# A change to a kernel

A Trainium2 kernel in raw Bass. Each change is traced through the code before it is run; then its result is given, and at the end why.

## The inputs

From the reference program:

~~~python
kernel_name = 'mk_gnn_resnorm_d2_gnn_r8_903ce2'
~~~

The reference program's inputs, by name, type and shape:

~~~text
x: float32 [6250, 128]
src: int32 [106250]
dst: int32 [106250]
edge_attr_4: float32 [106250, 4]
edge_attr_8: float32 [106250, 8]
L0_gnn_w_ih: float32 [512, 128]
L0_gnn_w_hh: float32 [512, 128]
L0_gnn_b_ih: float32 [512]
L0_gnn_b_hh: float32 [512]
L0_gnn_w_lin: float32 [128, 128]
L0_gnn_b_lin: float32 [128]
L1_gnn_W_up_s: float32 [32, 32]
L1_gnn_W_up_v: float32 [32, 32]
L1_gnn_A1: float32 [8, 64]
L1_gnn_b1: float32 [64]
L1_gnn_A2: float32 [64, 64]
L1_gnn_b2: float32 [64]
L1_gnn_A3: float32 [64, 128]
L1_gnn_W_out_s: float32 [64, 32]
L1_gnn_W_out_v: float32 [64, 32]
~~~

## The kernel

This version passes the check below. Parts that the changes do not touch are left out, as marked.

~~~python
from contextlib import ExitStack
import numpy as np
import concourse.bass as bass
from concourse import mybir
F32 = mybir.dt.float32
F32R = mybir.dt.float32r
I32 = mybir.dt.int32
BF16 = mybir.dt.bfloat16
ALU = mybir.AluOpType
ACT = mybir.ActivationFunctionType
P = 128
NODES, DIM, HID = 6250, 128, 128
EDGES = 106250
STEPS = EDGES // NODES
MUL = 32
NODE_TILES = -(-NODES // P)
NODE_COLS = NODE_TILES * P
LAST_ROWS = NODES - (NODE_TILES - 1) * P
CHUNK = 512
CHUNKS = [(c, min(CHUNK, NODE_COLS - c)) for c in range(0, NODE_COLS, CHUNK)]
NCH = len(CHUNKS)
FOURS = [range(n, min(n + 4, NODE_TILES)) for n in range(0, NODE_TILES, 4)]
WORK = [(t, c) for t in range(1, STEPS) for c in range(NCH)]
AHEAD = 6
GATES = (0, 2, 1, 3)
SLOTS = 5
GROUP = 8
HALF = GROUP // 2
SUPER = 64
EDGE_TILES = -(-(-(-EDGES // P)) // SUPER) * SUPER
NGROUP = EDGE_TILES // GROUP
NHALF = 2 * NGROUP
QUAD = 64
ROUNDS = NODE_TILES
TURN = NODE_COLS
FAR = 1 << 24
MSG = 2 * P
RING = 4
# ... lines 39 to 41 left out
START = window_starts()
WINDOWS = [np.flatnonzero(START == g) for g in np.unique(START)]
NWIN = len(WINDOWS)
FIRST = {int(w[0]): i for i, w in enumerate(WINDOWS)}
LAST = {int(w[-1]): i for i, w in enumerate(WINDOWS)}
WINDOW_OF = {int(tile): i for i, w in enumerate(WINDOWS) for tile in w}
def build(nc, t):
    ctx = ExitStack()
    with ctx:
        def sb(name, shape, dt=F32, scope=ctx):
            return scope.enter_context(nc.sbuf_tensor(name, shape, dt))
        def ps(name, shape, dt=F32, scope=ctx):
            return scope.enter_context(nc.psum_tensor(name, shape, dt))
        def sem(name):
            return ctx.enter_context(nc.semaphore(name))
        x1 = sb("x1", [P, NODE_TILES, DIM])
        dst = sb("dst", [P, EDGE_TILES])
        rel = sb("rel", [P, EDGE_TILES])
# ... lines 60 to 65 left out
        ident = sb("ident", [P, P])
        eps = sb("eps", [P, 1])
# ... lines 68 to 72 left out
        w_out = sb("w_out", [P, MSG])
# ... lines 74 to 76 left out
        stats = sb("stats", [P, NODE_TILES, 6])
        moments = sb("moments", [P, NODE_TILES, 2])
        rstd = sb("rstd", [P, NODE_TILES])
        slot_cols = 4 * 4 * HID
        pool_cols = SLOTS * slot_cols + 2 * CHUNK
        shared = sb("shared", [P, NODE_COLS + pool_cols])
        acc = shared[:, 0:NODE_TILES * MSG].rearrange("p (n f) -> p n f", f=MSG)
        banks = [ps(f"bank{i}", [P, 512]) for i in range(8)]
        s_const = sem("s_const")
        s_wait = [sem(f"s_gather{i}") for i in range(SLOTS)]
        def flat_view(tile):
            return tile[:].rearrange("p a n -> p (a n)")
        def flat(tile, slot):
            return tile[:, slot].rearrange("p a n -> p (a n)")
        def root(act_e, c, s_mom, s_sqrt):
            tiles = slice(FOURS[c][0], FOURS[c][-1] + 1)
            act_e.wait_ge(s_mom, c + 1)
            act_e.activation(rstd[:, tiles], moments[:, tiles, 1], ACT.Sqrt, bias=eps[:]).then_inc(s_sqrt, 1)
        def normalise(dve, residual, s_sum, s_st, s_mom, s_sqrt, s_rstd, s_norm):
            def moments_of(c):
                dve.wait_ge(s_st, c + 1)
                for n in FOURS[c]:
                    last = dve.bn_aggr(moments[:, n, :], stats[:, n, :])
                last.then_inc(s_mom, 1)
            def invert(c):
                tiles = slice(FOURS[c][0], FOURS[c][-1] + 1)
                dve.wait_ge(s_sqrt, c + 1)
                dve.reciprocal(rstd[:, tiles], rstd[:, tiles]).then_inc(s_rstd, 1)
            def stats_of(c):
                dve.wait_ge(s_sum, c + 1)
                for n in FOURS[c]:
                    last = dve.bn_stats(stats[:, n, :], x1[:, n, :])
                last.then_inc(s_st, 1)
            def scale_rows(c):
                dve.wait_ge(s_rstd, c + 1)
                for n in FOURS[c]:
                    last = dve.tensor_scalar(x1[:, n, :], x1[:, n, :], moments[:, n, 0:1], rstd[:, n:n + 1],
                                             ALU.subtract, ALU.mult)
                last.then_inc(s_norm, 1)
# ... lines 116 to 127 left out
        with ExitStack() as scope:
# ... lines 129 to 180 left out
            with nc.Block() as block:
                @block.sync
                def _(sp):
                    sp.dma_start(seq_index[:], t["seq_index"]).then_inc(s_seq, 16)
                    sp.dma_start(w_ih, t["w_ih"]).then_inc(s_wts, 16)
                    for i in range(len(parts)):
                        sp.dma_start(x_t[:, part_cols(i)], t["x_t"][:, part_cols(i)]).then_inc(s_xt[i], 16)
                    for tile, name in ((ident[:], "ident"), (bias2[:], "bias2"), (w_hh, "w_hh"), (w_lin[:], "w_lin")):
                        sp.dma_start(tile, t[name]).then_inc(s_idx, 16)
                    for n in range(NODE_TILES):
                        sp.wait_ge(s_row[n % 2], n // 2 + 1)
                        sp.dma_start(t["gates"][n * P:(n + 1) * P, :], in_rows[:, n % 8, :]).then_inc(s_store[n % 8], 16)
                    sp.wait_ge(z_gate, 3 * NCH)
                    sp.dma_start(dst_int, t["dst"]).then_inc(s_const, 16)
                    sp.dma_start(base_row[:], t["base_row"]).then_inc(s_const, 16)
                    sp.dma_start(base_turn[:], t["base_turn"]).then_inc(s_const, 16)
                    small = [(tile[:], t[name]) for tile, name in (
                        (src_index, "src"), (w_up, "w_up"), (a1, "a1"), (a2, "a2"),
                        (a3, "a3"), (b12, "b12"), (w_out, "w_out"), (b_lin, "b_lin"), (iota, "iota"))]
                    large = [(x1[:, tiles[0]:tiles[-1] + 1, :].rearrange("p a d -> p (a d)"),
                              t["x_nodes"][:, tiles[0] * DIM:(tiles[-1] + 1) * DIM]) for tiles in FOURS]
                    large += [(attr[:, k, :], t["attr4"][:, k * EDGE_TILES:(k + 1) * EDGE_TILES]) for k in range(4)]
                    loads = small + large
                    for i, (tile, source) in enumerate(loads):
                        sp.wait_ge(s_act, 8 * (i + 1))
                        sp.dma_start(tile, source).then_inc(s_rest, 16)
                    sp.wait_ge(s_rest, 16 * len(loads))
                @block.gpsimd
                def _(pool):
                    pool.memset(ones[:], 1.0)
                    pool.memset(eps[:], 1e-5).then_inc(s_set, 1)
                    pool.wait_ge(s_set, 1)
                    pool.wait_ge(s_seq, 16)
                    for c, (c0, width) in enumerate(CHUNKS):
                        if c:
                            pool.wait_ge(s_in, c0 // P)
                        if c >= SLOTS:
                            pool.wait_ge(z_rows[c % SLOTS], rows_of(c - SLOTS))
                        for n in range(c0 // P, (c0 + width) // P):
                            pool.indirect_dma_start(
                                out=x1[:, n, :], out_offset=None, in_=t["x_rows"],
                                in_offset=bass.IndirectOffsetOnAxis(ap=seq_index[:, n * STEPS:n * STEPS + 1], axis=0),
                            ).then_inc(z_rows[c % SLOTS], 16)
                    for i in range(8):
                        pool.wait_ge(s_store[i], 16 * len(range(i, NODE_TILES, 8)))
                    for k, (step, c) in enumerate(WORK):
                        if k >= SLOTS:
                            pool.wait_ge(s_turned, k - SLOTS + 1)
                        c0, width = CHUNKS[c]
                        for j in range(width // P):
                            col = (c0 // P + j) * STEPS + step
                            pool.indirect_dma_start(
                                out=rows[:, k % SLOTS, j, :], out_offset=None, in_=t["gates"],
                                in_offset=bass.IndirectOffsetOnAxis(ap=seq_index[:, col:col + 1], axis=0),
                            ).then_inc(s_wait[k % SLOTS], 16)
# ... lines 236 to 401 left out
                def _(dve):
# ... lines 403 to 514 left out
                    for k, (step, c) in enumerate(WORK):
# ... lines 516 to 529 left out
                        dve.wait_ge(s_fc, k + 1)
                        dve.tensor_tensor(here, keep, added, ALU.add).then_inc(s_cell, 1)
                        if step >= 2 and besides:
                            besides.pop(0)()
# ... lines 534 to 543 left out
            with nc.Block() as block:
                @block.gpsimd
                def _(pool):
                    pool.memset(shared[:, 0:NODE_TILES * MSG], 0.0).then_inc(s_zero, 1)
                    pool.wait_ge(s_zero, 1)
                @block.tensor
                def _(pe):
# ... lines 551 to 558 left out
                    def turn_back(c):
# ... lines 560 to 567 left out
                        last.then_inc(s_back, 1)
                    def turn(c):
                        pe.wait_ge(s_norm, c + 1)
                        if c >= 2:
                            pe.wait_ge(s_x1c, c - 1)
                        for j, n in enumerate(FOURS[c]):
                            last = pe.transpose(banks[2 + c % 2][:, j * P:(j + 1) * P], x1[:, n, :], ident[:])
                        last.then_inc(s_x1t, 1)
                    def project(c):
                        pe.wait_ge(s_x1c, c + 1)
                        if c >= 2:
                            pe.wait_ge(s_up, c - 1)
                        for j, n in enumerate(FOURS[c]):
                            last = pe.matmul(banks[4 + c % 2][:, j * P:(j + 1) * P], x1t[:, c % 2, j, :], w_up[:],
                                             start=True, stop=True)
                        last.then_inc(s_upp, 1)
                    pe.matmul(banks[7][0:1, 0:1], count[:], ones[:], start=True, stop=True).then_inc(s_count, 1)
                    for c in range(len(FOURS) + 5):
                        if c < len(FOURS):
# ... lines 587 to 594 left out
                def _(dve):
                    def residual(c):
                        tiles = FOURS[c]
                        here = x1[:, tiles[0]:tiles[-1] + 1, :]
                        dve.wait_ge(s_back, c + 1)
                        dve.tensor_tensor(here, here, banks[6 + c % 2][:, 0:P * len(tiles)].rearrange(
                            "p (a d) -> p a d", d=P), ALU.add).then_inc(s_sum, 1)
                    dve.wait_ge(s_count, 1)
                    dve.tensor_scalar(missed[:], banks[7][0:1, 0:1], float(EDGES), float(ROUNDS - 1),
                                      ALU.is_lt, ALU.mult).then_inc(s_prep, 1)
                    dve.wait_ge(s_prep, 10)
                    dve.tensor_scalar(rounds_word[:], missed[:], 1.0, None, ALU.add).then_inc(s_prep, 1)
                    dve.wait_ge(s_prep, 11)
                    normalise(dve, residual, s_sum, s_st, s_mom, s_sqrt, s_rstd, s_norm)
                @block.scalar
                def _(act_e):
                    def copy_linear(c):
# ... lines 612 to 615 left out
                        act_e.activation(lin_t[:, c % 2, 0:width], banks[c % 2][:, 0:width], ACT.Identity,
                                         bias=b_lin[:]).then_inc(s_lin, 1)
                    def copy_turned(c):
                        width = P * len(FOURS[c])
# ... lines 620 to 622 left out
                        act_e.activation(flat(x1t, c % 2)[:, 0:width], banks[2 + c % 2][:, 0:width],
                                         ACT.Copy).then_inc(s_x1c, 1)
                    def copy_projected(c):
                        width = P * len(FOURS[c])
# ... lines 627 to 629 left out
                        act_e.activation(flat(up, c % 2)[:, 0:width], banks[4 + c % 2][:, 0:width], ACT.Copy,
                                         scale=float(1 / np.sqrt(np.float32(MUL)))).then_inc(s_up, 1)
                    for c in range(len(FOURS) + 5):
                        if c < len(FOURS):
# ... lines 634 to 641 left out
                def _(sp):
                    for c, tiles in enumerate(FOURS):
                        sp.wait_ge(s_up, c + 1)
                        sp.dma_start(t["table"][tiles[0] * P:(tiles[-1] + 1) * P, :].rearrange("(a p) d -> p a d", p=P),
                                     up[:, c % 2, 0:len(tiles), :]).then_inc(s_table[c % 2], 16)
                    for i in range(2):
                        sp.wait_ge(s_table[i], 16 * len(range(i, len(FOURS), 2)))
# ... lines 649 to 653 left out
        side = sb("side", [P, 2, HALF, 3, MUL])
        select = sb("select", [P, RING, HALF, P])
        wrap = sb("wrap", [P, EDGE_TILES])
        e_rel, e_turn = sem("e_rel"), sem("e_turn")
        e_feats = [sem("e_feats0"), sem("e_feats1")]
        e_gather = [sem(f"e_gather{i}") for i in range(4)]
        e_p1, e_h1, e_p2, e_h2, e_w, e_scaled = (sem(n) for n in ("e_p1", "e_h1", "e_p2", "e_h2", "e_w", "e_scaled"))
        e_sel, e_msg, e_half, e_acc = (sem(n) for n in ("e_sel", "e_msg", "e_half", "e_acc"))
        e_side, e_free, e_next = (sem(n) for n in ("e_side", "e_free", "e_next"))
        e_sems = [e_rel, e_turn, *e_feats, *e_gather, e_p1, e_h1, e_p2, e_h2, e_w, e_scaled,
                  e_sel, e_msg, e_half, e_acc, e_side, e_free, e_next]
        mlp_bank, weight_bank, scaled_bank, acc_bank = banks[0], banks[1:3], banks[3:5], banks[5:7]
        slot_bank = banks[7][:, 0:P].rearrange("p (j n) -> p j n", j=1)
        rounds = nc.values_load(rounds_word[0:1, 0:1], min_val=1, max_val=ROUNDS)
        with nc.Fori(0, rounds):
            with nc.Block() as block:
                @block.sync
                def _(sp):
                    for s in range(EDGE_TILES // SUPER):
                        if s >= 2:
                            sp.wait_ge(e_p1, GROUP * (s - 1))
                        sp.dma_start(feats[:, s % 2, :], t["attr8"][s]).then_inc(e_feats[s % 2], 16)
                @block.gpsimd
                def _(pool):
                    for hg in range(NHALF):
                        if hg >= 4:
                            pool.wait_ge(e_msg, hg - 3)
                        for j in range(HALF):
                            tile = hg * HALF + j
                            pool.indirect_dma_start(
                                out=sender[:, hg % 4, j, :], out_offset=None, in_=t["table"],
                                in_offset=bass.IndirectOffsetOnAxis(ap=src_index[:, tile:tile + 1], axis=0),
                            ).then_inc(e_gather[hg % 4], 16)
                @block.tensor
                def _(pe):
                    def mlp1(g):
                        if g >= NGROUP:
                            return
                        s, b = divmod(g, SUPER // GROUP)
                        if b == 0:
                            pe.wait_ge(e_feats[s % 2], 16 * (s // 2 + 1))
                        if g:
                            pe.wait_ge(e_h2, g)
                        pe.matmul(mlp_bank[:], a1[:, b * P:(b + 1) * P], feats[:, s % 2, :],
                                  start=True, stop=True).then_inc(e_p1, 1)
                    def mlp2(g):
                        if g >= NGROUP:
                            return
                        pe.wait_ge(e_h1, g + 1)
                        pe.matmul(mlp_bank[:], a2[:], h1[:, g % 2, :], start=True, stop=True).then_inc(e_p2, 1)
                    def mlp3(hg):
                        if hg >= NHALF:
                            return
                        g, half = divmod(hg, 2)
                        if half == 0:
                            pe.wait_ge(e_h2, g + 1)
                        if hg >= 2:
                            pe.wait_ge(e_scaled, 2 * (hg - 1))
                        for j in range(HALF):
                            channels = slice(64 * half, 64 * half + 64)
                            last = pe.matmul(weight_bank[hg % 2][:, j * P:(j + 1) * P],
                                             h2[channels, g % 2, j * P:(j + 1) * P],
                                             a3[channels, :], start=True, stop=True)
                        last.then_inc(e_w, 1)
                    def sum_receivers(hg):
                        if hg < 0:
                            return
                        pe.wait_ge(e_sel, hg + 1)
                        pe.wait_ge(e_msg, hg + 1)
                        for j in range(HALF):
                            tile = hg * HALF + j
                            i = WINDOW_OF[tile]
                            if tile in FIRST and i >= 2:
                                pe.wait_ge(e_acc, i - 1)
                            last = pe.matmul(acc_bank[i % 2][:, 0:MSG], select[:, hg % RING, j, :],
                                             msg[:, hg % RING, j].rearrange("p k u -> p (k u)"),
                                             start=(tile in FIRST), stop=(tile in LAST))
                        last.then_inc(e_half, 1)
                    for g in range(2):
                        mlp1(g)
                        mlp2(g)
                        mlp3(g)
                    for g in range(NGROUP):
                        mlp1(g + 2)
                        mlp3(2 * g + 2)
                        sum_receivers(2 * g - 1)
                        mlp2(g + 2)
                        mlp3(2 * g + 3)
                        sum_receivers(2 * g)
                    sum_receivers(NHALF - 1)
                @block.scalar
                def _(act_e):
                    def silu1(g):
                        if g >= NGROUP:
                            return
                        act_e.wait_ge(e_p1, g + 1)
                        if g >= 2:
                            act_e.wait_ge(e_p2, g - 1)
                        act_e.activation(h1[:, g % 2, :], mlp_bank[:], ACT.Silu, bias=b12[:, 0:1]).then_inc(e_h1, 1)
                    def silu2(g):
                        if g >= NGROUP:
                            return
                        act_e.wait_ge(e_p2, g + 1)
                        if g >= 2:
                            act_e.wait_ge(e_w, 2 * (g - 1))
                        act_e.activation(h2[:, g % 2, :], mlp_bank[:], ACT.Silu, bias=b12[:, 1:2]).then_inc(e_h2, 1)
                    def by_attributes(pair):
                        hg, i = divmod(pair, 2)
                        w = weight_bank[hg % 2][:].rearrange("p (j v r u) -> p j v r u", j=HALF, v=2, r=2)
                        wy = scaled_bank[i][:].rearrange("p (j v k u) -> p j v k u", j=2, v=2, k=4)
                        act_e.wait_ge(e_w, hg + 1)
                        if pair >= 2:
                            act_e.wait_ge(e_free, pair - 1)
                        for j in range(2):
                            tile = hg * HALF + 2 * i + j
                            for k in range(4):
                                last = act_e.activation(wy[:, j, :, k, :], w[:, 2 * i + j, :, min(k, 1), :], ACT.Copy,
                                                        scale=attr[:, k, tile:tile + 1])
                        last.then_inc(e_scaled, 1)
                    for g in range(2):
                        silu1(g)
                        silu2(g)
                    for g in range(NGROUP):
                        by_attributes(4 * g)
                        by_attributes(4 * g + 1)
                        silu1(g + 2)
                        by_attributes(4 * g + 2)
                        by_attributes(4 * g + 3)
                        silu2(g + 2)
                @block.vector
                def _(dve):
                    dve.tensor_copy(slot_bank[:, 0], iota[:]).then_inc(e_rel, 1)
                    dve.wait_ge(e_rel, 1)
                    def selections(hg):
                        if hg >= NHALF:
                            return
                        if hg >= RING:
                            dve.wait_ge(e_half, hg - RING + 1)
                        dve.tensor_tensor(select[:, hg % RING], slot_bank.to_broadcast([P, HALF, P]),
                                          rel[:, hg * HALF:(hg + 1) * HALF].rearrange("p (j n) -> p j n", n=1)
                                          .to_broadcast([P, HALF, P]), ALU.is_equal).then_inc(e_sel, 1)
                    def products(pair):
                        hg, i = divmod(pair, 2)
                        tiles = slice(2 * i, 2 * i + 2)
                        m, along = msg[:, hg % RING, tiles], side[:, hg % 2, tiles]
                        row = sender[:, hg % 4, tiles].rearrange("p j (k u) -> p j k u", k=4)
                        wy = scaled_bank[i][:].rearrange("p (j v k u) -> p j v k u", j=2, v=2, k=4)
                        dve.wait_ge(e_scaled, pair + 1)
                        dve.tensor_tensor(along, row[:, :, 1:4, :], wy[:, :, 1, 1:4, :], ALU.mult).then_inc(e_side, 1)
                        dve.tensor_tensor(m[:, :, 0:4], row[:, :, 0:1, :].to_broadcast([P, 2, 4, MUL]), wy[:, :, 0],
                                          ALU.mult)
                        dve.tensor_tensor(m[:, :, 4:7], row[:, :, 1:4, :], wy[:, :, 1, 0:1, :].to_broadcast([P, 2, 3, MUL]),
                                          ALU.mult).then_inc(e_free, 1)
                    def messages(hg):
                        dve.wait_ge(e_gather[hg % 4], 16 * HALF * (hg // 4 + 1))
                        products(2 * hg)
                        products(2 * hg + 1)
                        dve.wait_ge(e_side, 2 * hg + 2)
                        dve.tensor_reduce(msg[:, hg % RING, :, 7, :], side[:, hg % 2].rearrange("p j k u -> p j u k"),
                                          mybir.AxisListType.X, ALU.add).then_inc(e_msg, 1)
                    def add_window(i):
                        start = QUAD * int(START[WINDOWS[i][0]])
                        block, turn = divmod(start, P)
                        dve.wait_ge(e_half, int(WINDOWS[i][-1]) // HALF + 1)
                        if i:
                            dve.wait_ge(e_acc, i)
                        pieces = {0: [(0, P, 0)], 64: [(64, P, 0), (0, 64, 1)]}[turn]
                        for low, high, after in pieces:
                            here = acc[low:high, block + after, :]
                            last = dve.tensor_tensor(here, here, acc_bank[i % 2][low:high, 0:MSG], ALU.add)
                        last.then_inc(e_acc, 1)
                    selections(0)
                    done = 0
                    for hg in range(NHALF):
                        messages(hg)
                        selections(hg + 1)
                        while done < NWIN and WINDOWS[done][-1] < (hg - 1) * HALF:
                            add_window(done)
                            done += 1
                    for i in range(done, NWIN):
                        add_window(i)
                    dve.wait_ge(e_acc, NWIN)
            with nc.Block() as block:
                @block.sync
                def _(sp):
                    sums = shared[:, 0:NODE_TILES * MSG]
                    turned = t["turned"]
                    with sp.If(rounds > 1):
                        sp.dma_start(turned, sums).then_inc(e_turn, 16)
                        sp.wait_ge(e_turn, 16)
                        sp.dma_start(sums[:, 0:(NODE_TILES - 1) * MSG], turned[:, MSG:]).then_inc(e_turn, 16)
                        sp.dma_start(sums[:, (NODE_TILES - 1) * MSG:], turned[:, 0:MSG]).then_inc(e_turn, 16)
                        sp.wait_ge(e_turn, 48)
            with nc.Block() as block:
                @block.gpsimd
                def _(pool):
                    with pool.If(rounds > 1):
                        step = feats[:].rearrange("p s n -> p (s n)")[:, 0:EDGE_TILES]
                        pool.tensor_scalar(dst[:], dst[:], -float(P), None, ALU.add).then_inc(e_next, 1)
                        pool.wait_ge(e_next, 1)
                        pool.tensor_scalar(wrap[:], dst[:], 0.0, float(TURN), ALU.is_lt, ALU.mult).then_inc(e_next, 1)
                        pool.wait_ge(e_next, 2)
                        pool.tensor_tensor(dst[:], dst[:], wrap[:], ALU.add).then_inc(e_next, 1)
                        pool.wait_ge(e_next, 3)
                        pool.tensor_tensor(rel[:], dst[:], base_row[:], ALU.subtract).then_inc(e_next, 1)
                        pool.wait_ge(e_next, 4)
                        pool.tensor_scalar(wrap[:], rel[:], 0.0, None, ALU.is_ge).then_inc(e_next, 1)
                        pool.tensor_scalar(step, rel[:], float(P), None, ALU.is_lt).then_inc(e_next, 1)
                        pool.tensor_tensor(rel[:], rel[:], base_turn[:], ALU.add).then_inc(e_next, 1)
                        pool.wait_ge(e_next, 7)
                        pool.tensor_tensor(wrap[:], wrap[:], step, ALU.mult).then_inc(e_next, 1)
                        pool.wait_ge(e_next, 8)
                        pool.tensor_scalar(step, rel[:], float(P), -float(P), ALU.is_gt, ALU.mult).then_inc(e_next, 1)
                        pool.wait_ge(e_next, 9)
                        pool.tensor_tensor(rel[:], rel[:], step, ALU.add).then_inc(e_next, 1)
                        pool.wait_ge(e_next, 10)
                        pool.tensor_tensor(rel[:], rel[:], wrap[:], ALU.mult).then_inc(e_next, 1)
                        pool.wait_ge(e_next, 11)
                        pool.dma_reset(range(e_gather[0].num, e_gather[3].num + 1))
                        for s in e_sems:
                            pool.sem_clear(s)
        sums_t = sb("sums_t", [P, 2, 2, CHUNK])
        f_po, f_sum, f_mom, f_sqrt, f_rstd, f_norm, f_st, f_out, f_w, f_turn, f_low, f_high = (sem(n) for n in (
            "f_po", "f_sum", "f_mom", "f_sqrt", "f_rstd", "f_norm", "f_st", "f_out", "f_w", "f_turn", "f_low", "f_high"))
        scale = float(1 / np.sqrt(np.float32(2 * MUL))) / 10.0
        with nc.Block() as block:
            @block.tensor
            def _(pe):
                def turn(c):
                    if c >= 2:
                        pe.wait_ge(f_low, c - 1)
                        pe.wait_ge(f_high, c - 1)
                    for h in range(2):
                        for j, n in enumerate(FOURS[c]):
                            last = pe.transpose(banks[2 * (c % 2) + h][:, j * P:(j + 1) * P],
                                                acc[:, n, h * P:(h + 1) * P], ident[:])
                    last.then_inc(f_turn, 1)
                def project(c):
                    pe.wait_ge(f_low, c + 1)
                    pe.wait_ge(f_high, c + 1)
                    if c >= 2:
                        pe.wait_ge(f_sum, c - 1)
                    for j in range(len(FOURS[c])):
                        out, cols = banks[4 + c % 2][:, j * P:(j + 1) * P], slice(j * P, (j + 1) * P)
                        pe.matmul(out, sums_t[:, c % 2, 0, cols], w_out[:, 0:P], start=True, stop=False)
                        last = pe.matmul(out, sums_t[:, c % 2, 1, cols], w_out[:, P:2 * P], start=False, stop=True)
                    last.then_inc(f_po, 1)
                turn(0)
                pe.wait_ge(f_w, 1)
                for c in range(len(FOURS)):
                    if c + 1 < len(FOURS):
                        turn(c + 1)
                    project(c)
            @block.vector
            def _(dve):
                def copy_high(c):
                    width = P * len(FOURS[c])
                    dve.wait_ge(f_turn, c + 1)
                    if c >= 2:
                        dve.wait_ge(f_po, c - 1)
                    dve.tensor_copy(sums_t[:, c % 2, 1, 0:width], banks[2 * (c % 2) + 1][:, 0:width]).then_inc(f_high, 1)
                def residual(c):
                    tiles = FOURS[c]
                    here = x1[:, tiles[0]:tiles[-1] + 1, :].rearrange("p a d -> p (a d)")
                    if c + 1 < len(FOURS):
                        copy_high(c + 1)
                    dve.wait_ge(f_po, c + 1)
                    dve.scalar_tensor_tensor(here, banks[4 + c % 2][:, 0:P * len(tiles)], scale, here,
                                             ALU.mult, ALU.add).then_inc(f_sum, 1)
                view = w_out[3 * MUL:P, P:2 * P]
                dve.tensor_scalar(view, view, float(1 / np.sqrt(np.float32(3))), None, ALU.mult).then_inc(f_w, 1)
                copy_high(0)
                normalise(dve, residual, f_sum, f_st, f_mom, f_sqrt, f_rstd, f_norm)
            @block.scalar
            def _(act_e):
                def copy_low(c):
                    width = P * len(FOURS[c])
                    act_e.wait_ge(f_turn, c + 1)
                    if c >= 2:
                        act_e.wait_ge(f_po, c - 1)
                    act_e.activation(sums_t[:, c % 2, 0, 0:width], banks[2 * (c % 2)][:, 0:width],
                                     ACT.Copy).then_inc(f_low, 1)
                copy_low(0)
                for c in range(len(FOURS)):
                    if c + 1 < len(FOURS):
                        copy_low(c + 1)
                    root(act_e, c, f_mom, f_sqrt)
            @block.sync
            def _(sp):
                for c, tiles in enumerate(FOURS):
                    sp.wait_ge(f_norm, c + 1)
                    whole = [n for n in tiles if n < NODE_TILES - 1]
                    if whole:
                        sp.dma_start(t["out"][whole[0] * P:(whole[-1] + 1) * P, :].rearrange("(a p) d -> p a d", p=P),
                                     x1[:, whole[0]:whole[-1] + 1, :]).then_inc(f_out, 16)
                full = NODE_TILES - 1
                sp.dma_start(t["out"][full * P:NODES, :], x1[0:LAST_ROWS, full, :]).then_inc(f_out, 16)
                sp.wait_ge(f_out, 16 * (1 + -(-full // 4)))
def lay_out(i):
    a = {}
    pad = NODE_COLS - NODES
# ... lines 955 to 995 left out
        cols = slice(MUL + k, P, 3)
# ... lines 997 to 1004 left out
def kernel(**inputs):
# ... lines 1006 to 1009 left out
    t = {k: nc.dram_tensor(k + "_in", v.shape, mybir.dt.from_np(v.dtype), kind="ExternalInput").ap()
         for k, v in arrays.items()}
    t["table"] = nc.dram_tensor("table", (NODE_COLS, P), F32, kind="Internal").ap()
    t["gates"] = nc.dram_tensor("gates", (NODE_COLS, 4 * HID), F32, kind="Internal").ap()
    t["turned"] = nc.dram_tensor("turned", (P, NODE_TILES * MSG), F32, kind="Internal").ap()
    t["out"] = nc.dram_tensor("out", (NODES, DIM), F32, kind="ExternalOutput").ap()
# ... lines 1016 to 1019 left out
~~~

## The check

Each version is built for the chip and then run in the instruction-level simulator with its race detector on. The run must end, and the outputs must be finite and agree with the reference within bounds. A version can fail by a data race, a semaphore race, a deadlock, NaN or inf, wrong values, a read of memory that it has not written, or a refusal by the build. The simulator fills memory that was never written with NaN and refuses most reads of bytes that still belong to an earlier tile.

## Change 1, to the kernel above

~~~diff
--- before.py
+++ after.py
@@ -31,7 +31,7 @@
 NGROUP = EDGE_TILES // GROUP
 NHALF = 2 * NGROUP
 QUAD = 64
-ROUNDS = NODE_TILES
+ROUNDS = NODE_TILES + 1
 TURN = NODE_COLS
 FAR = 1 << 24
 MSG = 2 * P
@@ -45,6 +45,27 @@
 FIRST = {int(w[0]): i for i, w in enumerate(WINDOWS)}
 LAST = {int(w[-1]): i for i, w in enumerate(WINDOWS)}
 WINDOW_OF = {int(tile): i for i, w in enumerate(WINDOWS) for tile in w}
+COMPLETE = [sum(QUAD * int(START[w[0]]) < (n + 1) * P for w in WINDOWS) for n in range(NODE_TILES)]
+def added_by(hg):
+    return sum(int(w[-1]) < (hg - 1) * HALF for w in WINDOWS)
+def finish_groups():
+    groups = []
+    for n in range(NODE_TILES):
+        g = groups[-1] + 1 if groups else 1
+        while g <= NGROUP - 2 and added_by(2 * g - 1) < COMPLETE[n]:
+            g += 1
+        if g > NGROUP - 2:
+            break
+        groups.append(g)
+    return groups
+FINISH = finish_groups()
+TILE_AT = {g: n for n, g in enumerate(FINISH)}
+EARLY = len(FINISH)
+ROOT_AT = (80, NGROUP - 3)
+ROOT_END = [4 * (sum(g <= at - 2 for g in FINISH) // 4) for at in ROOT_AT]
+ROOTS = [range(a, b) for a, b in zip([0] + ROOT_END, ROOT_END + [NODE_TILES])]
+SCALE_AT = {2 * at + 3 + i // (1 + b): tiles[0] // 4 + i for b, (at, tiles) in enumerate(zip(ROOT_AT, ROOTS))
+            for i in range(len(tiles) // 4)}
 def build(nc, t):
     ctx = ExitStack()
     with ctx:
@@ -599,6 +620,8 @@
                         dve.wait_ge(s_back, c + 1)
                         dve.tensor_tensor(here, here, banks[6 + c % 2][:, 0:P * len(tiles)].rearrange(
                             "p (a d) -> p a d", d=P), ALU.add).then_inc(s_sum, 1)
+                    view = w_out[3 * MUL:P, P:2 * P]
+                    dve.tensor_scalar(view, view, float(1 / np.sqrt(np.float32(3))), None, ALU.mult)
                     dve.wait_ge(s_count, 1)
                     dve.tensor_scalar(missed[:], banks[7][0:1, 0:1], float(EDGES), float(ROUNDS - 1),
                                       ALU.is_lt, ALU.mult).then_inc(s_prep, 1)
@@ -654,16 +677,27 @@
         side = sb("side", [P, 2, HALF, 3, MUL])
         select = sb("select", [P, RING, HALF, P])
         wrap = sb("wrap", [P, EDGE_TILES])
+        late = NODE_TILES - EARLY
+        sums_t = sb("sums_t", [P, late, MSG])
+        y_low = shared[:, NODE_TILES * MSG:NODE_TILES * MSG + 36 * DIM].rearrange("p (n d) -> p n d", d=DIM)
+        y_high = sb("y_high", [P, NODE_TILES - 36, DIM])
         e_rel, e_turn = sem("e_rel"), sem("e_turn")
         e_feats = [sem("e_feats0"), sem("e_feats1")]
         e_gather = [sem(f"e_gather{i}") for i in range(4)]
         e_p1, e_h1, e_p2, e_h2, e_w, e_scaled = (sem(n) for n in ("e_p1", "e_h1", "e_p2", "e_h2", "e_w", "e_scaled"))
         e_sel, e_msg, e_half, e_acc = (sem(n) for n in ("e_sel", "e_msg", "e_half", "e_acc"))
         e_side, e_free, e_next = (sem(n) for n in ("e_side", "e_free", "e_next"))
+        f_turn, f_copy, f_proj, f_sum, f_st, f_mom = (sem(n) for n in (
+            "f_turn", "f_copy", "f_proj", "f_sum", "f_st", "f_mom"))
+        f_sqrt, f_rstd, f_norm, f_out = (sem(n) for n in ("f_sqrt", "f_rstd", "f_norm", "f_out"))
         e_sems = [e_rel, e_turn, *e_feats, *e_gather, e_p1, e_h1, e_p2, e_h2, e_w, e_scaled,
-                  e_sel, e_msg, e_half, e_acc, e_side, e_free, e_next]
+                  e_sel, e_msg, e_half, e_acc, e_side, e_free, e_next,
+                  f_turn, f_copy, f_proj, f_sum, f_st, f_mom, f_sqrt, f_rstd, f_norm, f_out]
         mlp_bank, weight_bank, scaled_bank, acc_bank = banks[0], banks[1:3], banks[3:5], banks[5:7]
         slot_bank = banks[7][:, 0:P].rearrange("p (j n) -> p j n", j=1)
+        scale = float(1 / np.sqrt(np.float32(2 * MUL))) / 10.0
+        def y_of(low, high):
+            return y_low[:, low:high] if high <= 36 else y_high[:, low - 36:high - 36]
         rounds = nc.values_load(rounds_word[0:1, 0:1], min_val=1, max_val=ROUNDS)
         with nc.Fori(0, rounds):
             with nc.Block() as block:
@@ -673,6 +707,15 @@
                         if s >= 2:
                             sp.wait_ge(e_p1, GROUP * (s - 1))
                         sp.dma_start(feats[:, s % 2, :], t["attr8"][s]).then_inc(e_feats[s % 2], 16)
+                    for c, tiles in enumerate(FOURS):
+                        sp.wait_ge(f_norm, c + 1)
+                        low, high = tiles[0], tiles[-1] + 1
+                        if high < NODE_TILES:
+                            sp.dma_start(t["out"][low * P:high * P, :].rearrange("(a p) d -> p a d", p=P),
+                                         y_of(low, high)).then_inc(f_out, 16)
+                        else:
+                            sp.dma_start(t["out"][low * P:NODES, :],
+                                         y_high[0:LAST_ROWS, low - 36, :]).then_inc(f_out, 16)
                 @block.gpsimd
                 def _(pool):
                     for hg in range(NHALF):
@@ -694,12 +737,16 @@
                             pe.wait_ge(e_feats[s % 2], 16 * (s // 2 + 1))
                         if g:
                             pe.wait_ge(e_h2, g)
+                        if g >= 3 and g - 3 in TILE_AT:
+                            pe.wait_ge(f_sum, TILE_AT[g - 3] + 1)
                         pe.matmul(mlp_bank[:], a1[:, b * P:(b + 1) * P], feats[:, s % 2, :],
                                   start=True, stop=True).then_inc(e_p1, 1)
                     def mlp2(g):
                         if g >= NGROUP:
                             return
                         pe.wait_ge(e_h1, g + 1)
+                        if g >= 2 and g - 2 in TILE_AT:
+                            pe.wait_ge(f_copy, TILE_AT[g - 2] + 1)
                         pe.matmul(mlp_bank[:], a2[:], h1[:, g % 2, :], start=True, stop=True).then_inc(e_p2, 1)
                     def mlp3(hg):
                         if hg >= NHALF:
@@ -729,6 +776,30 @@
                                              msg[:, hg % RING, j].rearrange("p k u -> p (k u)"),
                                              start=(tile in FIRST), stop=(tile in LAST))
                         last.then_inc(e_half, 1)
+                    def turn_sums(n, bank):
+                        pe.wait_ge(e_acc, COMPLETE[n])
+                        for h in range(2):
+                            last = pe.transpose(bank[:, h * P:(h + 1) * P], acc[:, n, h * P:(h + 1) * P], ident[:])
+                        last.then_inc(f_turn, 1)
+                    def project(n, bank, place):
+                        pe.wait_ge(f_copy, n + 1)
+                        pe.matmul(bank[:, 0:P], sums_t[:, place, 0:P], w_out[:, 0:P], start=True, stop=False)
+                        pe.matmul(bank[:, 0:P], sums_t[:, place, P:MSG], w_out[:, P:MSG],
+                                  start=False, stop=True).then_inc(f_proj, 1)
+                    def turn_beside(g):
+                        if g not in TILE_AT:
+                            return
+                        pe.wait_ge(e_h1, min(g + 3, NGROUP))
+                        if g + 3 > NGROUP:
+                            pe.wait_ge(e_h2, NGROUP)
+                        if TILE_AT[g]:
+                            pe.wait_ge(f_sum, TILE_AT[g])
+                        turn_sums(TILE_AT[g], mlp_bank)
+                    def project_beside(g):
+                        if g not in TILE_AT:
+                            return
+                        pe.wait_ge(e_h2, min(g + 3, NGROUP))
+                        project(TILE_AT[g], mlp_bank, 0)
                     for g in range(2):
                         mlp1(g)
                         mlp2(g)
@@ -736,11 +807,19 @@
                     for g in range(NGROUP):
                         mlp1(g + 2)
                         mlp3(2 * g + 2)
+                        turn_beside(g)
                         sum_receivers(2 * g - 1)
                         mlp2(g + 2)
                         mlp3(2 * g + 3)
+                        project_beside(g)
                         sum_receivers(2 * g)
                     sum_receivers(NHALF - 1)
+                    pe.wait_ge(e_scaled, 2 * NHALF)
+                    pe.wait_ge(f_sum, EARLY)
+                    for n in range(EARLY, NODE_TILES):
+                        turn_sums(n, banks[n - EARLY])
+                    for n in range(EARLY, NODE_TILES):
+                        project(n, banks[n - EARLY], n - EARLY)
                 @block.scalar
                 def _(act_e):
                     def silu1(g):
@@ -770,6 +849,11 @@
                                 last = act_e.activation(wy[:, j, :, k, :], w[:, 2 * i + j, :, min(k, 1), :], ACT.Copy,
                                                         scale=attr[:, k, tile:tile + 1])
                         last.then_inc(e_scaled, 1)
+                    def roots(batch):
+                        tiles = slice(ROOTS[batch][0], ROOTS[batch][-1] + 1)
+                        act_e.wait_ge(f_mom, ROOTS[batch][-1] + 1)
+                        act_e.activation(rstd[:, tiles], moments[:, tiles, 1], ACT.Sqrt,
+                                         bias=eps[:]).then_inc(f_sqrt, 1)
                     for g in range(2):
                         silu1(g)
                         silu2(g)
@@ -780,6 +864,9 @@
                         by_attributes(4 * g + 2)
                         by_attributes(4 * g + 3)
                         silu2(g + 2)
+                        if g in ROOT_AT:
+                            roots(ROOT_AT.index(g))
+                    roots(len(ROOT_AT))
                 @block.vector
                 def _(dve):
                     dve.tensor_copy(slot_bank[:, 0], iota[:]).then_inc(e_rel, 1)
@@ -822,22 +909,75 @@
                             here = acc[low:high, block + after, :]
                             last = dve.tensor_tensor(here, here, acc_bank[i % 2][low:high, 0:MSG], ALU.add)
                         last.then_inc(e_acc, 1)
+                    def copy_sums(n, bank, place):
+                        dve.wait_ge(f_turn, n + 1)
+                        dve.tensor_copy(sums_t[:, place], bank[:, 0:MSG]).then_inc(f_copy, 1)
+                    def residual(n, bank):
+                        dve.wait_ge(f_proj, n + 1)
+                        dve.scalar_tensor_tensor(y_of(n, n + 1)[:, 0], bank[:, 0:P], scale, x1[:, n, :],
+                                                 ALU.mult, ALU.add).then_inc(f_sum, 1)
+                    def stats_of(n):
+                        dve.wait_ge(f_sum, n + 1)
+                        dve.bn_stats(stats[:, n, :], y_of(n, n + 1)[:, 0]).then_inc(f_st, 1)
+                    def moments_of(n):
+                        dve.wait_ge(f_st, n + 1)
+                        dve.bn_aggr(moments[:, n, :], stats[:, n, :]).then_inc(f_mom, 1)
+                    def invert(batch):
+                        tiles = slice(ROOTS[batch][0], ROOTS[batch][-1] + 1)
+                        dve.wait_ge(f_sqrt, batch + 1)
+                        dve.reciprocal(rstd[:, tiles], rstd[:, tiles]).then_inc(f_rstd, 1)
+                    def scale_rows(c, batch):
+                        dve.wait_ge(f_rstd, batch + 1)
+                        for n in FOURS[c]:
+                            row = y_of(n, n + 1)[:, 0]
+                            last = dve.tensor_scalar(row, row, moments[:, n, 0:1], rstd[:, n:n + 1],
+                                                     ALU.subtract, ALU.mult)
+                        last.then_inc(f_norm, 1)
+                    def beside_first(g):
+                        if g in TILE_AT:
+                            copy_sums(TILE_AT[g], mlp_bank, 0)
+                        if g - 1 in TILE_AT:
+                            stats_of(TILE_AT[g - 1])
+                        if g - 1 in ROOT_AT:
+                            invert(ROOT_AT.index(g - 1))
+                    def beside_second(g):
+                        if g in TILE_AT:
+                            residual(TILE_AT[g], mlp_bank)
+                        if g - 1 in TILE_AT:
+                            moments_of(TILE_AT[g - 1])
                     selections(0)
                     done = 0
                     for hg in range(NHALF):
                         messages(hg)
+                        if hg % 2:
+                            beside_second(hg // 2)
+                        else:
+                            beside_first(hg // 2)
+                        if hg in SCALE_AT:
+                            scale_rows(SCALE_AT[hg], 0 if SCALE_AT[hg] in [n // 4 for n in ROOTS[0]] else 1)
                         selections(hg + 1)
                         while done < NWIN and WINDOWS[done][-1] < (hg - 1) * HALF:
                             add_window(done)
                             done += 1
                     for i in range(done, NWIN):
                         add_window(i)
-                    dve.wait_ge(e_acc, NWIN)
+                    for n in range(EARLY, NODE_TILES):
+                        copy_sums(n, banks[n - EARLY], n - EARLY)
+                    for n in range(EARLY, NODE_TILES):
+                        residual(n, banks[n - EARLY])
+                    for n in range(EARLY, NODE_TILES):
+                        stats_of(n)
+                    for n in range(EARLY, NODE_TILES):
+                        moments_of(n)
+                    invert(len(ROOT_AT))
+                    for c in range(ROOTS[-1][0] // 4, len(FOURS)):
+                        scale_rows(c, len(ROOT_AT))
             with nc.Block() as block:
                 @block.sync
                 def _(sp):
                     sums = shared[:, 0:NODE_TILES * MSG]
                     turned = t["turned"]
+                    sp.wait_ge(f_out, 16 * len(FOURS))
                     with sp.If(rounds > 1):
                         sp.dma_start(turned, sums).then_inc(e_turn, 16)
                         sp.wait_ge(e_turn, 16)
@@ -849,106 +989,33 @@
                 def _(pool):
                     with pool.If(rounds > 1):
                         step = feats[:].rearrange("p s n -> p (s n)")[:, 0:EDGE_TILES]
+                        pool.tensor_scalar(step, rel[:], 0.0, float(FAR), ALU.is_gt, ALU.mult).then_inc(e_next, 1)
+                        pool.wait_ge(e_next, 1)
+                        pool.tensor_tensor(dst[:], dst[:], step, ALU.add).then_inc(e_next, 1)
+                        pool.wait_ge(e_next, 2)
                         pool.tensor_scalar(dst[:], dst[:], -float(P), None, ALU.add).then_inc(e_next, 1)
-                        pool.wait_ge(e_next, 1)
+                        pool.wait_ge(e_next, 3)
                         pool.tensor_scalar(wrap[:], dst[:], 0.0, float(TURN), ALU.is_lt, ALU.mult).then_inc(e_next, 1)
-                        pool.wait_ge(e_next, 2)
+                        pool.wait_ge(e_next, 4)
                         pool.tensor_tensor(dst[:], dst[:], wrap[:], ALU.add).then_inc(e_next, 1)
-                        pool.wait_ge(e_next, 3)
+                        pool.wait_ge(e_next, 5)
                         pool.tensor_tensor(rel[:], dst[:], base_row[:], ALU.subtract).then_inc(e_next, 1)
-                        pool.wait_ge(e_next, 4)
+                        pool.wait_ge(e_next, 6)
                         pool.tensor_scalar(wrap[:], rel[:], 0.0, None, ALU.is_ge).then_inc(e_next, 1)
                         pool.tensor_scalar(step, rel[:], float(P), None, ALU.is_lt).then_inc(e_next, 1)
                         pool.tensor_tensor(rel[:], rel[:], base_turn[:], ALU.add).then_inc(e_next, 1)
-                        pool.wait_ge(e_next, 7)
+                        pool.wait_ge(e_next, 9)
                         pool.tensor_tensor(wrap[:], wrap[:], step, ALU.mult).then_inc(e_next, 1)
-                        pool.wait_ge(e_next, 8)
+                        pool.wait_ge(e_next, 10)
                         pool.tensor_scalar(step, rel[:], float(P), -float(P), ALU.is_gt, ALU.mult).then_inc(e_next, 1)
-                        pool.wait_ge(e_next, 9)
+                        pool.wait_ge(e_next, 11)
                         pool.tensor_tensor(rel[:], rel[:], step, ALU.add).then_inc(e_next, 1)
-                        pool.wait_ge(e_next, 10)
+                        pool.wait_ge(e_next, 12)
                         pool.tensor_tensor(rel[:], rel[:], wrap[:], ALU.mult).then_inc(e_next, 1)
-                        pool.wait_ge(e_next, 11)
+                        pool.wait_ge(e_next, 13)
                         pool.dma_reset(range(e_gather[0].num, e_gather[3].num + 1))
                         for s in e_sems:
                             pool.sem_clear(s)
-        sums_t = sb("sums_t", [P, 2, 2, CHUNK])
-        f_po, f_sum, f_mom, f_sqrt, f_rstd, f_norm, f_st, f_out, f_w, f_turn, f_low, f_high = (sem(n) for n in (
-            "f_po", "f_sum", "f_mom", "f_sqrt", "f_rstd", "f_norm", "f_st", "f_out", "f_w", "f_turn", "f_low", "f_high"))
-        scale = float(1 / np.sqrt(np.float32(2 * MUL))) / 10.0
-        with nc.Block() as block:
-            @block.tensor
-            def _(pe):
-                def turn(c):
-                    if c >= 2:
-                        pe.wait_ge(f_low, c - 1)
-                        pe.wait_ge(f_high, c - 1)
-                    for h in range(2):
-                        for j, n in enumerate(FOURS[c]):
-                            last = pe.transpose(banks[2 * (c % 2) + h][:, j * P:(j + 1) * P],
-                                                acc[:, n, h * P:(h + 1) * P], ident[:])
-                    last.then_inc(f_turn, 1)
-                def project(c):
-                    pe.wait_ge(f_low, c + 1)
-                    pe.wait_ge(f_high, c + 1)
-                    if c >= 2:
-                        pe.wait_ge(f_sum, c - 1)
-                    for j in range(len(FOURS[c])):
-                        out, cols = banks[4 + c % 2][:, j * P:(j + 1) * P], slice(j * P, (j + 1) * P)
-                        pe.matmul(out, sums_t[:, c % 2, 0, cols], w_out[:, 0:P], start=True, stop=False)
-                        last = pe.matmul(out, sums_t[:, c % 2, 1, cols], w_out[:, P:2 * P], start=False, stop=True)
-                    last.then_inc(f_po, 1)
-                turn(0)
-                pe.wait_ge(f_w, 1)
-                for c in range(len(FOURS)):
-                    if c + 1 < len(FOURS):
-                        turn(c + 1)
-                    project(c)
-            @block.vector
-            def _(dve):
-                def copy_high(c):
-                    width = P * len(FOURS[c])
-                    dve.wait_ge(f_turn, c + 1)
-                    if c >= 2:
-                        dve.wait_ge(f_po, c - 1)
-                    dve.tensor_copy(sums_t[:, c % 2, 1, 0:width], banks[2 * (c % 2) + 1][:, 0:width]).then_inc(f_high, 1)
-                def residual(c):
-                    tiles = FOURS[c]
-                    here = x1[:, tiles[0]:tiles[-1] + 1, :].rearrange("p a d -> p (a d)")
-                    if c + 1 < len(FOURS):
-                        copy_high(c + 1)
-                    dve.wait_ge(f_po, c + 1)
-                    dve.scalar_tensor_tensor(here, banks[4 + c % 2][:, 0:P * len(tiles)], scale, here,
-                                             ALU.mult, ALU.add).then_inc(f_sum, 1)
-                view = w_out[3 * MUL:P, P:2 * P]
-                dve.tensor_scalar(view, view, float(1 / np.sqrt(np.float32(3))), None, ALU.mult).then_inc(f_w, 1)
-                copy_high(0)
-                normalise(dve, residual, f_sum, f_st, f_mom, f_sqrt, f_rstd, f_norm)
-            @block.scalar
-            def _(act_e):
-                def copy_low(c):
-                    width = P * len(FOURS[c])
-                    act_e.wait_ge(f_turn, c + 1)
-                    if c >= 2:
-                        act_e.wait_ge(f_po, c - 1)
-                    act_e.activation(sums_t[:, c % 2, 0, 0:width], banks[2 * (c % 2)][:, 0:width],
-                                     ACT.Copy).then_inc(f_low, 1)
-                copy_low(0)
-                for c in range(len(FOURS)):
-                    if c + 1 < len(FOURS):
-                        copy_low(c + 1)
-                    root(act_e, c, f_mom, f_sqrt)
-            @block.sync
-            def _(sp):
-                for c, tiles in enumerate(FOURS):
-                    sp.wait_ge(f_norm, c + 1)
-                    whole = [n for n in tiles if n < NODE_TILES - 1]
-                    if whole:
-                        sp.dma_start(t["out"][whole[0] * P:(whole[-1] + 1) * P, :].rearrange("(a p) d -> p a d", p=P),
-                                     x1[:, whole[0]:whole[-1] + 1, :]).then_inc(f_out, 16)
-                full = NODE_TILES - 1
-                sp.dma_start(t["out"][full * P:NODES, :], x1[0:LAST_ROWS, full, :]).then_inc(f_out, 16)
-                sp.wait_ge(f_out, 16 * (1 + -(-full // 4)))
 def lay_out(i):
     a = {}
     pad = NODE_COLS - NODES
~~~

### Trace

1. The diff, hunk by hunk.
 - `ROUNDS` becomes 50; module tables `COMPLETE`, `FINISH`, `TILE_AT`, `EARLY`, `ROOTS` and `SCALE_AT` appear.
 - The in-place scaling of `w_out[96:128, 128:256]` moves to the node block on the vector engine, and `f_w` goes.
 - New `sums_t` `[P, late, 256]`, `y_low` (tail of `shared`), `y_high`; ten `f_` semaphores join `e_sems`.
 - Sync: 13 output DMAs behind `f_norm`, counted on `f_out`.
 - Tensor: `mlp1`/`mlp2` gain waits; `turn_sums`/`project` use `mlp_bank`, and late tiles use `banks[0..]`.
 - Scalar: `roots` after groups 80 and 101 and at the end.
 - Vector: copy, residual, stats, moments, invert and `scale_rows` are spread over the `hg` trips, with a tail.
 - The turning block waits `f_out`, and the block after it marks consumed edges with `FAR`. The final block is removed.

2. Sizes. `NODE_TILES` = 49, `EDGE_TILES` = 832, `NGROUP` = 104, `NHALF` = 208, and `FOURS` has 13 entries, the last holding only tile 48. `shared` has 6272 + 5·2048 + 1024 = 17536 columns. `acc` ends at 12544 and `y_low` at 12544 + 4608 = 17152, so it fits. `y_high` has 13 tiles; tile 48 is index 12. Tile 35 gives `high` = 36 (low part) and tile 36 gives index 0 of the high part, so no group straddles them. The rest of the SBUF total cannot be formed because allocations are left out.

3. Does `w_out` reach the projection scaled? `sp.wait_ge(s_rest, 16 * len(loads))` in an earlier block closes the load. The new `tensor_scalar` has no increment, but the same queue later runs `missed` with `s_prep` and the whole of `normalise`; the Trainium skill's PSUM page calls the VectorE queue strict FIFO. The readers are in a later `Block`, behind the `s_norm` traffic. It is scaled once, outside the loop, which suits more rounds too.

4. `mlp_bank`, middle trip g with `g in TILE_AT`. The writes in tensor order are `mlp1(g+2)`, transpose, `mlp2(g+2)`, project, `mlp1(g+3)`. The transpose waits `e_h1 >= g+3`, which is `silu1(g+2)` done. `mlp2(g+2)` waits `f_copy` for `TILE_AT[g]`. The projection waits `e_h2 >= g+3`. `mlp1(g+3)` waits `f_sum` for `TILE_AT[(g+3)-3]`. Each reader is closed by a wait before the next write. At g = 102, `mlp1(104)` and `mlp2(104)` return; `min(105, 104)` and the extra `e_h2` wait cover this, and the tail waits `f_sum, EARLY`.

5. Can these waits form a cycle? Scalar group g issues `by_attributes(4g)`, `(4g+1)`, then `silu1(g+2)`. The vector engine in trip 2g needs `e_scaled` 4g+2, then `f_turn`; the tensor engine's transpose needs, besides `f_sum` and `e_acc` counts from earlier vector trips, `silu1(g+2)`, whose waits are `e_p1` g+3 and `e_p2` g+1, both already issued. In trip 2g+1 the residual needs `f_proj`; the projection needs `silu2(g+2)`, which follows `by_attributes(4g+3)`. That one waits `e_free` 4g+2, reached by `products(4g+1)` in trip 2g. No cycle.

6. Is `acc` complete before its transpose? `turn_sums` waits `e_acc >= COMPLETE[n]`, the windows starting below (n+1)·128. Later windows start at or above that row. `added_by(2g-1)` windows are added by the end of vector trip 2g-1, before the copy in trip 2g, so the wait is met. The two projection matmuls use `start=True` then `start=False` on the same columns, as the PSUM page requires, and nothing stands between them.

7. How many tiles finish by the root points? `window_starts` is left out, so this is an estimate. Receivers advance about 128 nodes per 17 edge tiles (850 edge tiles / 50), and a group is 8 edge tiles. The first `ROOT_END` counts g ≤ 78, the second g ≤ 99: 21 groups are 168 edge tiles, about 9.9 node tiles. If a window is chosen near its tile's mean row, node tile n finishes near g = (17n+29)/8, giving about 35 and 45 tiles. Rounded to fours: 32 and 44. So `ROOTS` is about [0,32), [32,44), [44,49). Even a shifted rule leaves a difference of 9 or more, so the middle range holds at least two fours.

8. The root and invert order: `roots(0)` follows scalar group 80 and waits `f_mom` for tiles whose moments come no later than trip 159. `invert(0)` is in trip 162, before `by_attributes(326)` is needed. `roots(1)` follows group 101, `invert(1)` is in trip 204. These close through `f_sqrt` and `f_rstd`.

9. Does every four get a `scale_rows`? `SCALE_AT` is a dict with key `2 * at + 3 + i // (1 + b)`. For b = 0: 163 + i, i = 0..7, keys 163 to 170, all distinct, values 0..7. For b = 1: at = 101, base 205, `i // 2`. i = 0 gives key 205 value 8; i = 1 gives key 205 value 9; i = 2 gives key 206 value 10. A dict keeps the later value, so key 205 holds 9 and value 8 disappears.

10. Does some other line scale group 8? The trip loop runs `scale_rows(SCALE_AT[hg], ...)` once per key, with one integer value. The tail is `for c in range(ROOTS[-1][0] // 4, len(FOURS))`, which is 11 and 12. Group 8 is in neither. Other middle sizes are no better: with exactly two fours, i = 0 and 1 still share key 205.

11. Follow `f_norm`. Increments: 8 from the first batch, 2 from keys 205 and 206, 2 from the tail, total 12. The sync loop reads `sp.wait_ge(f_norm, c + 1)` for c = 0..12, so its last wait is for 13. `last.then_inc(f_norm, 1)` in `scale_rows` is the only increment. At c = 8 the wait for 9 is met by group 9's increment, so unscaled rows 4096 to 4607 go out first; the DMA reads bytes last written by the residual, an older finished write, so no race arises there. Groups 9, 10 and 11 are sent after the increments of 10, 11 and 12, each behind its own scaling. At c = 12 the queue stops at 12 < 13.

12. Remaining places. `f_out` would need 16·13 = 208, and 13 DMAs would give it, but only 12 are issued. Late tiles use `banks[n - EARLY]`; with about 47 early tiles these are banks 0 and 1, covered by `f_sum` and `e_scaled` 416. `ROUNDS` = 50 gives 49 turns before the last finish, the identity; `FAR` keeps consumed edges from matching again, subject to the left-out initial `rel`.

13. Weighing. The hang is met on every schedule once the middle batch has two fours, which step 7 supports with margin though `window_starts` is unseen. The unscaled group would be wrong values, but the run would have to end before the comparison. No race was found earlier. The forecast is a deadlock on `f_norm`.

Verdict before the run: it deadlocks (chance of passing: 4 in 100).

### Result

The version deadlocked.

~~~text
DeadlockException: Deadlock detected!
simulate(): machine quiescent with 5 timeline(s) still parked — deadlock:
  Core 0: PL waits for ACT, ACT waits for PL.
  The program has branches, so an instruction said to be still to come may never run.
  Core 0: PL is stuck at I-30824 (EventSemaphore, just after kernel.py:726): barrier_Pool_Activation_PE_DVE_SP_gather (Sem96) is 3 and must be >= 4. ACT I-30815 (Drain, just after kernel.py:855) adds 1 on each pass of its loop, and ACT is stuck in that loop at I-30816; 11 more instructions would add to it.
  Core 0: ACT is stuck at I-30816 (EventSemaphore, just after kernel.py:855): barrier_Pool_Activation_PE_DVE_SP_release (Sem97) is 0 and must be >= 1. PL I-30825 (EventSemaphore) would add 4, but comes 1 instruction after I-30824, where PL is stuck; 2 more instructions would add to it.
  Core 0: SP is stuck at I-16380 (DMACopy, kernel.py:717): f_norm (Sem206) is 12 and must be >= 13. DVE I-30004 (TensorScalarPtr, kernel.py:933) adds 1 on each pass of its loop, and DVE is stuck in that loop at I-30820; 11 more instructions would add to it.
  Core 0: PE is stuck at I-30818 (EventSemaphore, just after kernel.py:787): barrier_Pool_Activation_PE_DVE_SP_release (Sem97) is 0 and must be >= 1. PL I-30825 (EventSemaphore) would add 4, but comes 1 instruction after I-30824, where PL is stuck; 2 more instructions would add to it.
  ... the rest is left out
~~~

## Trying a fix

Steps 9 to 11 found this fault. SP's line shows `f_norm` (Sem206) at 12, needing 13: key 205 of `SCALE_AT` keeps only one of two groups. Distinct keys must supply the missing increment; `TILE_AT` needs none, since its groups strictly increase.

~~~diff
--- before.py
+++ after.py
@@ -65,5 +65,5 @@
 ROOT_END = [4 * (sum(g <= at - 2 for g in FINISH) // 4) for at in ROOT_AT]
 ROOTS = [range(a, b) for a, b in zip([0] + ROOT_END, ROOT_END + [NODE_TILES])]
-SCALE_AT = {2 * at + 3 + i // (1 + b): tiles[0] // 4 + i for b, (at, tiles) in enumerate(zip(ROOT_AT, ROOTS))
+SCALE_AT = {2 * at + 3 + i: tiles[0] // 4 + i for at, tiles in zip(ROOT_AT, ROOTS)
             for i in range(len(tiles) // 4)}
 def build(nc, t):
~~~

The middle batch gets keys 205, 206 and, if it has three fours, 207, all below `NHALF` = 208 and after `invert(1)` in trip 204. The observed 12 excludes four fours, which the old keys would have left at 11. All 13 increments then come in group order, and `f_out` can reach 208. The risk is a hidden race or wrong value in the tail or output, since the hang came before the comparison; it looks modest. Chance of passing: 86 in 100.

The patched version passed the check.

The run confirms that distinct keys cure the fault: it ended with outputs within bounds, though the patched version was not run on a chip. The patch adds no wait and keeps the schedule beside the trips. It gives up only the pairing of two scalings in one trip of the middle batch, which the old keys aimed at but the dict could not hold. A list of groups per key would give that pairing. The pass does not say which group had been lost.

## Why change 1 failed

The deciding rule is arithmetic in the code: equal keys of a Python dict overwrite each other, and a wait is met only when the increments add up to its threshold. Before the change, `normalise` and the final sync loop both went by `FOURS`, with no table of keys between them in the printed lines; the loop that drives `normalise` is left out, but that version passed, so all its waits on `f_norm` were met. A chip would be harmed too: the instruction that should raise the semaphore is not in the program.

The trace in hindsight. The forecast was right. Steps 9 to 11 decided it, and their total of increments held.

Step 7 holds false numbers. "(850 edge tiles / 50)" should be about 830 / 48.8 (106250 / 128 and 6250 / 128), which still gives 17. From its own formula it says "giving about 35", but (17·35 + 29) / 8 is exactly 78, so tiles 0 to 35 count: 36, rounding to 36, not 32.

Steps 7, 9, 10, 11 and 12 use split points that rest on the left-out `window_starts`; step 9's keys 163 to 170 and its values 0..7 and 8 to 10 follow from them. With 36 the lost group would be 9, and the total is still 9 + 1 + 2 = 12. The failing run settles that exactly one four was lost, so the middle batch has two or three fours. The pass of the patched version agrees with both sizes. It shows no second fault that the hang had hidden, but by itself it does not settle the turned rounds of step 12.

To carry over. When a schedule is a dict comprehension whose key is computed, for instance by integer division, list the keys for each batch and look for repeats, then compare the increments that survive with the last wait on that semaphore.
